# Two-layer cross-attention block with expert attention and routed gated feed-forward

A Trainium2 kernel in raw Bass, and a series of changes to it. Each change is traced through the code, then its result is given.

Five engine programs run side by side, and only the counts of named semaphores order them. SP loads the inputs except kv, which ACT loads, and stores the two halves of outT. PE, ACT and DVE walk one step counter s below LAST = 103, and inside a step the b loop starts each block's stage at a fixed offset such as 4 * b + 5. From step F4 = 71 the feed-forward part works through 28 chunks, 14 per half: PE's up, ACT's silu, DVE's hidden, a split of the hidden values into hhi and hlo, and PE's down, which sums three products per chunk into PB[6] for the first half and PB[5] for the second. When a half's down_done count is complete, its bank is copied into outT.

## The inputs

The reference program's inputs, by name, type and shape:

~~~text
x: float32 [8, 128, 128]
ctx_1024: float32 [8, 128, 128]
L0_xattn_wqg: float32 [128]
L0_xattn_bqg: float32 [128]
L0_xattn_wkg: float32 [128]
L0_xattn_bkg: float32 [128]
L0_xattn_wvg: float32 [128]
L0_xattn_bvg: float32 [128]
L0_xattn_wql: float32 [128]
L0_xattn_bql: float32 [128]
L0_xattn_wkl: float32 [128]
L0_xattn_bkl: float32 [128]
L0_xattn_wvl: float32 [128]
L0_xattn_bvl: float32 [128]
L0_xattn_wp: float32 [128]
L0_xattn_bp: float32 [128]
L0_ffn_sim_matrix: float32 [128, 16]
L0_ffn_gates: float32 [16]
L0_ffn_q_proj: float32 [16, 128, 64]
L0_ffn_k_proj: float32 [16, 128, 64]
L0_ffn_v_proj: float32 [16, 128, 64]
L0_ffn_o_proj: float32 [16, 64, 128]
L1_xattn_Wk: float32 [128, 128]
L1_xattn_bk: float32 [128]
L1_xattn_Wq: float32 [128, 128]
L1_xattn_bq: float32 [128]
L1_xattn_Wc: float32 [128, 128]
L1_xattn_bc: float32 [128]
L1_ffn_Wg: float32 [128, 8]
L1_ffn_W1: float32 [8, 128, 176]
L1_ffn_W2: float32 [8, 128, 176]
L1_ffn_W3: float32 [8, 176, 128]
L1_ffn_Ws1: float32 [128, 352]
L1_ffn_Ws2: float32 [128, 352]
L1_ffn_Ws3: float32 [352, 128]
~~~

## The kernel

This version passes the check below. Parts that the changes do not touch are left out, as marked.

~~~python
import math
from contextlib import ExitStack
import concourse.bass as bass
from concourse import mybir
F32 = mybir.dt.float32
F32R = mybir.dt.float32r
BF16 = mybir.dt.bfloat16
I32 = mybir.dt.int32
ALU = mybir.AluOpType
ACT = mybir.ActivationFunctionType
AX = mybir.AxisListType
NB = 8
T = 128
C = 128
H0, D0 = 4, 32
E0, HD = 16, 64
H1, D1 = 16, 8
E1, HID = 8, 176
HS = 2 * HID
HALF = NB // 2
EPS = 1e-5
NEG = -1e30
RUP = HS + E1 * HID
NSHARED = HS // 128
NROUTED = E1 * HID // 128
NCH = NSHARED + NROUTED + 1
S0_SCALE = C ** -0.5
A_SCALE = HD ** -0.5
S1_SCALE = D1 ** -0.5
Q3 = 4 * NB + 3
F4 = Q3 + 4 * NB + 4
LAST = F4 + 2 * NCH + 4
ON_POOL = 2 * NCH - 2
WQG, BQG, WQL, BQL, WVG, BVG, WVL, BVL, WP = range(9)
R_BP, R_BC, R_BK, R_BQ = range(4)
def bc(ap, axis, n):
    a = ap.unsqueeze(axis)
    shape = list(a.shape)
    shape[axis] = n
    return a.to_broadcast(shape)
def diag(tile, start):
    a = tile.rearrange("p h c -> p (h c)")
    return bass.AP(a.tensor, a.offset + start, [list(a.ap[0]), [128 + D1, 8], [1, D1]])
def build(nc, x_d, ctx_d, ctxT_d, cols_d, rows_d, kv_d, wattn_d, wqkv_d, wo_d, wa_d, wb_d, wdn_d, wg_d, out_d):
    starts, ends = {}, {}
    with ExitStack() as ctx:
        def sb(name, shape, dt=F32):
            t = ctx.enter_context(nc.sbuf_tensor(name, shape, dt))
            ends[name] = nc.sbuf_base
            starts[name] = nc.sbuf_base - math.prod(shape[1:]) * mybir.dt.size(dt)
            return t
        def over(name, shape, dt, under, skip=0):
            at = starts[under] + skip
            assert at + math.prod(shape[1:]) * mybir.dt.size(dt) <= ends[under]
            return nc.alloc_sbuf_tensor_at(name, shape, dt, offset=at)
        def sem(name):
            return ctx.enter_context(nc.semaphore(name))
# ... lines 58 to 161 left out
        PB = [ctx.enter_context(nc.psum_tensor(f"bank{i}", [128, 512], F32)) for i in range(8)]
# ... lines 163 to 207 left out
        whi_ready = sem("whi_ready"); wlo_ready = sem("wlo_ready"); wdlo_ready = sem("wdlo_ready"); down_done = sem("down_done");
        out_ready = sem("out_ready"); stored = sem("stored")
        def bs(hf):
            return slice(HALF * hf, HALF * hf + HALF)
        def head_rows(h):
            return slice(D0 * h, D0 * h + D0)
        def chunk_rows(ch):
            return min(128, RUP - 128 * ch)
        def is_routed(k):
            return NSHARED <= k % NCH < NSHARED + NROUTED
        def n_routed(k):
            return NROUTED * (k // NCH) + min(max(k % NCH + 1 - NSHARED, 0), NROUTED)
        def routed_chunk(r):
            return (r - 1) // NROUTED * NCH + NSHARED + (r - 1) % NROUTED
        def tail(hf):
            return Q3 + 4 * (HALF * hf + HALF - 1) + 15
        def score_bank(u):
            return (0, 2, 7)[u % 3]
        def key_bank(hf):
            return 0 if hf else 5
        def turned_key_bank(b):
            return (6, 7, 5, 2, 3, 2, 0, 7)[b]
        def query_bank(b):
            return 7 if b < HALF else 6
        def pv_bank(b):
            return 4 if b % 2 == 0 else 5
        def router_bank(hf):
            return 5 if hf else 6
        def weights_in(hf):
            return tail(hf) + 9
        def b_read(eng, k):
            if is_routed(k):
                eng.wait_ge(prod_ready, n_routed(k))
            else:
                eng.wait_ge(hid_ready, k + 1)
        block = ctx.enter_context(nc.Block())
        @block.sync
        def _(sp):
            sp.dma_start(xr[:, bs(0), :], x_d[:, bs(0), :]).then_inc(ld_x[0], 16)
            sp.dma_start(colsim[:, :], cols_d).then_inc(ld_vec, 16)
            sp.dma_start(rowv[:, :], rows_d.partition_broadcast(128)).then_inc(ld_vec, 16)
            sp.dma_start(cx[:, bs(0), :], ctx_d[:, bs(0), :]).then_inc(ld_ctx[0], 16)
            sp.dma_start(xr[:, bs(1), :], x_d[:, bs(1), :]).then_inc(ld_x[1], 16)
            sp.dma_start(cx[:, bs(1), :], ctx_d[:, bs(1), :]).then_inc(ld_ctx[1], 16)
            sp.dma_start(cxT[:, :], ctxT_d).then_inc(ld_ctxT, 16)
            sp.dma_start(wattn[:, :, :], wattn_d).then_inc(ld_attn, 16)
            sp.dma_start(wqkv[:, :, :], wqkv_d).then_inc(ld_qkv, 16)
            sp.dma_start(wo[:, :, :], wo_d).then_inc(ld_o, 16)
            sp.dma_start(wa[:, :], wa_d).then_inc(ld_up, 16)
            sp.dma_start(wb[:, :], wb_d).then_inc(ld_up, 16)
            sp.dma_start(wg[:, :], wg_d).then_inc(ld_up, 16)
            full = RUP // 128
            sp.dma_start(wdn[:, 0:full, :], wdn_d[0:full * 128, :].rearrange("(k p) c -> p k c", p=128)).then_inc(ld_dn, 16)
            sp.dma_start(wdn[0:RUP - full * 128, full, :], wdn_d[full * 128:RUP, :]).then_inc(ld_dn, 16)
            for hf in range(2):
                sp.wait_ge(out_ready, hf + 1)
                sp.dma_start(out_d[:, 512 * hf:512 * hf + 512], outT[:, hf, :]).then_inc(stored, 16)
            sp.wait_ge(stored, 32)
        @block.gpsimd
        def _(pool):
            steps = [0]
            def link(ins):
                steps[0] += 1
                ins.then_inc(pool_step, 1)
                pool.wait_ge(pool_step, steps[0])
            link(nc.gpsimd.memset(ident[:, :], 0.0))
            nc.gpsimd.affine_select(out=ident[:, :], in_=ident[:, :], compare_op=ALU.not_equal, fill=1.0, base=0,
                                    pattern=[[-1, 128]], channel_multiplier=1).then_inc(c_id, 1)
            nc.gpsimd.memset(m16[:, :], -0.5).then_inc(c_pool, 1)
            nc.gpsimd.iota(orderi[:, :], [[-1, E0]], base=E0, channel_multiplier=0).then_inc(c_pool, 1)
            def power(dst, src, signal):
                nc.gpsimd.tensor_tensor(dst, src, m16[:, 0:src.shape[1]], ALU.pow).then_inc(signal, 1)
            def rstd_of(n, k, b0, b1):
                pool.wait_ge(ve_ready, n)
                power(rstd[:, k, b0:b1], ve[:, k, b0:b1], rstd_ready)
            pool.wait_ge(c_pool, 2)
            rstd_of(1, 0, 0, HALF)
            rstd_of(2, 0, HALF, NB)
            nc.gpsimd.memset(ex[:, :, :], 0.0).then_inc(zeroed, 1)
            pool.wait_ge(ld_vec, 16 * 6)
            def add_bp(hf):
                pool.wait_ge(xn1_ready, hf + 1)
                nc.gpsimd.tensor_tensor(xr[:, bs(hf), :], xr[:, bs(hf), :], bc(rows[:, R_BP, :], 1, HALF), ALU.add).then_inc(xbp_ready, 1)
            def low_keys(hf):
                pool.wait_ge(khi_ready, hf + 1)
                nc.gpsimd.tensor_tensor(ksp[:, :, 1:4:2, :], bc(kf[:, hf, :].rearrange("p (g c) -> p g c", c=32), 2, 2),
                                        ksp[:, :, 0:4:2, :], ALU.subtract).then_inc(ksp_ready, 1)
            add_bp(0)
            nc.gpsimd.memset(parts[:, :, :], 0.0).then_inc(zeroed, 1)
            link(nc.gpsimd.memset(causal[:, :], 0.0))
            nc.gpsimd.affine_select(out=causal[:, :], in_=causal[:, :], compare_op=ALU.is_ge, fill=NEG, base=0,
                                    pattern=[[-1, T]], channel_multiplier=1).then_inc(c_pool, 1)
            add_bp(1)
            low_keys(0)
            pool.wait_ge(ssq_ready, 1)
            power(sim2[:, :], sim2[:, :], simr_ready)
            for hf in range(2):
                rstd_of(3 + hf, 1, HALF * hf, HALF * hf + HALF)
                pool.wait_ge(hn_ready, hf + 1)
                power(rhn[:, bs(hf)], hn[:, bs(hf)], rhn_ready)
                if hf == 0:
                    low_keys(1)
            pool.wait_ge(ksT_ps, NB)
            nc.gpsimd.memset(wparts[:, :, :], 0.0).then_inc(zeroed, 1)
            link(nc.gpsimd.memset(vm[:, :, :, :], 0.0))
            for p in range(2):
                for g in range(2):
                    ins = nc.gpsimd.memset(diag(vm[:, p, 8 * g:8 * g + 8, :], 64), 1.0)
            link(ins)
            def fill_vm(b):
                if b >= 2:
                    pool.wait_ge(pv_done, 4 * (b - 1))
                for g in range(2):
                    ins = nc.gpsimd.tensor_copy(diag(vm[:, b % 2, 8 * g:8 * g + 8, :], 0),
                                                cx[:, b, 64 * g:64 * g + 64].rearrange("p (h i) -> p h i", i=D1))
                ins.then_inc(vm_ready, 1)
            def mask_k(b):
                pool.wait_ge(ks_ready, b + 1)
                if b >= 2:
                    pool.wait_ge(s3_ready, 4 * (b - 1))
                for g in range(4):
                    ins = nc.gpsimd.tensor_tensor(km[:, b % 2, g, :, :], bc(ks[:, b, g, :].bitcast(F32), 1, 4),
                                                  bc(hmask[:, :], 2, T), ALU.mult)
                ins.then_inc(km_ready, 1)
            def add_bc(b):
                pool.wait_ge(xn3_ready, b + 1)
                nc.gpsimd.tensor_tensor(xr[:, b, :], xr[:, b, :], rows[:, R_BC, :], ALU.add).then_inc(xbc_ready, 1)
            pool.wait_ge(ld_ctx[0], 16)
            pool.wait_ge(ld_ctx[1], 16)
            pool.wait_ge(c_part, 1)
            for b in range(NB):
                rstd_of(5 + b, 2, b, b + 1)
# ... lines 340 to 345 left out
            def low_part(dst, src, hi):
                return nc.gpsimd.tensor_tensor(dst, src, hi.bitcast(F32), ALU.subtract)
            def split_x4(hf):
                cols4 = slice(512 * hf, 512 * hf + 512)
                pool.wait_ge(x4hi_ready, hf + 1)
                low_part(x4lo[:, cols4], xn4T[:, cols4], x4hi[:, cols4]).then_inc(x4lo_ready, 1)
            def split_up(ch):
                c = slice(128 * ch, 128 * ch + chunk_rows(ch))
                pool.wait_ge(whi_ready, ch + 1)
                low_part(walo[:, c], wa[:, c], wahi[:, c])
                low_part(wblo[:, c], wb[:, c], wbhi[:, c]).then_inc(wlo_ready, 1)
            def split_hidden(k):
                n = chunk_rows(k % NCH)
                pool.wait_ge(hhi_ready, k + 1)
                if k >= 3:
                    pool.wait_ge(down_done, k - 2)
                low_part(hlo[0:n, k % 3, :], hid[0:n, k % 2, :], hhi[0:n, k % 3, :]).then_inc(hlo_ready, 1)
            for s in range(Q3, LAST):
                for b in range(NB):
# ... lines 365 to 378 left out
        def _(act):
# ... lines 380 to 387 left out
            def exp_channels(hf):
                act.wait_ge(sc_ready, hf + 1)
                nc.scalar.activation(sc2[:, hf, :, :, :], sc[:, hf, :, :, :], ACT.Exp, scale=S0_SCALE).then_inc(sce_ready, 1)
            def take_xn2T(hf):
                act.wait_ge(xn2T_ps, hf + 1)
                nc.scalar.activation(xn2T[:, bs(hf), :].rearrange("p b t -> p (b t)"), PB[6 + hf][:, :], ACT.Copy).then_inc(xn2T_ready, 1)
            def gate_exp(hf):
                act.wait_ge(gin_ready, hf + 1)
                nc.scalar.activation(gex[:, 0:HALF, :], gin[:, 0:HALF, :], ACT.Exp).then_inc(gex_ready, 1)
            def take_rwT(hf):
                act.wait_ge(rwT_ps, hf + 1)
                nc.scalar.activation(rwT[:, bs(hf), :].rearrange("p b t -> p (b t)"), PB[7 if hf else 3][:, 0:256].bitcast(BF16), ACT.Copy).then_inc(rwT_ready, 1)
            def high_keys(hf):
                act.wait_ge(kf_ready, hf + 1)
                if hf == 1:
                    act.wait_ge(ksT_ps, HALF)
                nc.scalar.activation(ksp[:, :, 0:4:2, :].bitcast(F32R), bc(kf[:, hf, :].rearrange("p (g c) -> p g c", c=32), 2, 2),
                                     ACT.Copy).then_inc(khi_ready, 1)
            def take_ks(b):
                act.wait_ge(ksT_ps, b + 1)
                nc.scalar.activation(ks[:, b, :, :].rearrange("p g t -> p (g t)"), PB[turned_key_bank(b)][:, :], ACT.Copy).then_inc(ks_ready, 1)
            exp_channels(0)
            act.wait_ge(c_part, 1)
            nc.scalar.activation(identb[:, :], ident[:, :], ACT.Copy)
            high_keys(0)
            nc.scalar.activation(sel[:, :, :], bc(part16[:, :], 2, 128), ACT.Copy).then_inc(c_sel, 1)
            exp_channels(1)
            for b in range(HALF):
                take_ks(b)
            take_xn2T(0)
            nc.scalar.activation(sel2[:, :, :, :].rearrange("p r j d -> p (r j) d"), bc(part16[:, :], 2, HD), ACT.Copy)
            nc.scalar.activation(selw[:, :, :], bc(part8[:, :], 2, HID), ACT.Copy).then_inc(c_sel, 1)
            high_keys(1)
            take_ks(4)
# ... lines 422 to 426 left out
            def take_qkv(b):
                act.wait_ge(qkv_done, 4 * b + 4)
                if b >= 2:
                    act.wait_ge(aT_ps, b - 1)
                bank = PB[0 if b % 2 == 0 else 2]
                nc.scalar.activation(qk[:, b % 2, :], bank[:, 0:2 * HD], ACT.Copy)
                nc.scalar.activation(v2[:, b % 2, :, :], bc(bank[:, 2 * HD:3 * HD], 1, 2), ACT.Copy).then_inc(qk_ready, 1)
            def take_qkT(b):
                act.wait_ge(qkT_ps, b + 1)
                if b >= 2:
                    act.wait_ge(s2_ps, b - 1)
                nc.scalar.activation(qkT[:, b % 2, :, :].rearrange("p a t -> p (a t)"), PB[1][0:HD, 0:2 * T], ACT.Copy).then_inc(qkT_ready, 1)
            def exp2(b):
                act.wait_ge(s2_ready, b + 1)
# ... lines 441 to 445 left out
            def take_pT(b):
                act.wait_ge(pT2_ps, b + 1)
                if b >= 2:
                    act.wait_ge(aT_ps, b - 1)
                nc.scalar.activation(pT2[:, b % 2, :], PB[3][:, 0:T], ACT.Copy).then_inc(pT2_ready, 1)
            def take_aT(b):
                act.wait_ge(aT_ps, b + 1)
                if b >= 2:
                    act.wait_ge(mix_ready, 2 * (b - 1))
                nc.scalar.activation(aT[:, b % 2, :], PB[3][:, 0:T], ACT.Copy).then_inc(aT_ready, 1)
            def take_xn3T(b):
                act.wait_ge(xn3T_ps, b + 1)
                if b >= 1:
                    act.wait_ge(qp_ready, b)
                nc.scalar.activation(xn3T[:, :], PB[query_bank(b)][:, 0:T], ACT.Copy).then_inc(xn3T_ready, 1)
            def take_qs(b):
                act.wait_ge(qsT_ps, b + 1)
                nc.scalar.activation(qs[:, b, :, :].rearrange("p g t -> p (g t)"), PB[query_bank(b)][:, :], ACT.Copy).then_inc(qs_ready, 1)
            def exp3(u):
                act.wait_ge(mx3_ready, u + 1)
# ... lines 466 to 471 left out
            def take_exT(v):
                act.wait_ge(exT_ps, v + 1)
                if v >= 4:
                    act.wait_ge(pv_done, v - 3)
                nc.scalar.activation(exT[:, v % 4, :], PB[1 if v % 2 == 0 else 3][:, :], ACT.Copy).then_inc(exT_ready, 1)
            def take_xn4T(hf):
                act.wait_ge(xn4T_ps, hf + 1)
                nc.scalar.activation(xn4T[:, 512 * hf:512 * hf + 512], PB[router_bank(hf)][:, :], ACT.Copy).then_inc(xn4T_ready, 1)
                act.wait_ge(xn4T_ready, hf + 1)
                nc.scalar.activation(x4hi[:, 512 * hf:512 * hf + 512], xn4T[:, 512 * hf:512 * hf + 512], ACT.Copy).then_inc(x4hi_ready, 1)
            def high_weights(ch):
                n = chunk_rows(ch)
                c = slice(128 * ch, 128 * ch + n)
                if ch == 0:
# ... lines 486 to 488 left out
                    act.wait_ge(s3_ready, 4 * NB)
                nc.scalar.activation(wahi[:, c], wa[:, c], ACT.Copy)
                nc.scalar.activation(wbhi[:, c], wb[:, c], ACT.Copy)
                nc.scalar.activation(wdhi[0:n, ch, :], wdn[0:n, ch, :], ACT.Copy).then_inc(whi_ready, 1)
            def high_hidden(k):
                n = chunk_rows(k % NCH)
                act.wait_ge(hid_ready, k + 1)
                if k >= 3:
                    act.wait_ge(down_done, k - 2)
                nc.scalar.activation(hhi[0:n, k % 3, :], hid[0:n, k % 2, :], ACT.Copy).then_inc(hhi_ready, 1)
            def router_exp(hf):
                act.wait_ge(rin_ready, hf + 1)
                nc.scalar.activation(gex[:, 0:HALF, 0:E1], gin[:, 0:HALF, 0:E1], ACT.Exp).then_inc(rex_ready, 1)
            def take_wT(hf):
                act.wait_ge(wT_ps, hf + 1)
                nc.scalar.activation(wT[:, 512 * hf:512 * hf + 512], PB[router_bank(hf)][:, 0:256].bitcast(BF16), ACT.Copy).then_inc(wT_ready, 1)
            def silu(k):
                act.wait_ge(up_ready, k + 1)
                if k >= 2:
                    b_read(act, k - 2)
                n = chunk_rows(k % NCH)
                nc.scalar.activation(gated[0:n, k % 2, :], PB[0 if k % 2 == 0 else 2][0:n, :], ACT.Silu).then_inc(gated_ready, 1)
            def result(hf):
                act.wait_ge(down_done, NCH * (hf + 1))
                nc.scalar.activation(outT[:, hf, :], PB[5 if hf else 6][:, :], ACT.Copy).then_inc(out_ready, 1)
            for s in range(LAST):
                if s - F4 in (NCH + 3, 2 * NCH + 3):
                    result(0 if s - F4 == NCH + 3 else 1)
                if s == 2:
                    take_xn2T(1)
                if s == 12:
                    take_rwT(1)
                for b in reversed(range(NB)):
                    if s == 4 * b + 4:
                        take_qkv(b)
                    if s == 4 * b + 5:
                        take_qkT(b)
                    if s == 4 * b + 7:
                        exp2(b)
                    if s == 4 * b + 9:
                        take_pT(b)
                    if s == 4 * b + 10:
                        take_aT(b)
                    if s == 4 * b + 16:
                        take_xn3T(b)
# ... lines 534 to 541 left out
                for hf in range(2):
                    if s == tail(hf):
                        take_xn4T(hf)
                    if s == tail(hf) + 5:
                        router_exp(hf)
                    if s == weights_in(hf):
# ... lines 548 to 555 left out
        def _(dve):
            steps = [0]
            def link(ins):
                steps[0] += 1
                ins.then_inc(dve_step, 1)
                dve.wait_ge(dve_step, steps[0])
            V = nc.vector
# ... lines 563 to 570 left out
            def normalise(dst, k, b0, b1, n, signal):
                dve.wait_ge(rstd_ready, n)
                for b in range(b0, b1):
                    ins = V.tensor_scalar(dst[:, b, :], xr[:, b, :], mv[:, k, b, 0:1], rstd[:, k, b:b + 1],
                                          ALU.subtract, ALU.mult)
                ins.then_inc(signal, 1)
            def greatest(l, vi, e, n):
                link(V.tensor_reduce(gv[:, vi, 0:n], l, AX.X, ALU.max))
                link(V.tensor_tensor(ga[:, 0:n, 0:e], l, bc(gv[:, vi, 0:n], 2, e), ALU.is_equal))
            def earliest(f, vi, e, n):
                link(V.tensor_tensor(ga[:, 0:n, 0:e], ga[:, 0:n, 0:e], bc(order[:, E0 - e:E0], 1, n), ALU.mult))
                link(V.tensor_reduce(gv[:, vi, 0:n], ga[:, 0:n, 0:e], AX.X, ALU.max))
                link(V.tensor_tensor(f, ga[:, 0:n, 0:e], bc(gv[:, vi, 0:n], 2, e), ALU.is_equal))
# ... lines 584 to 595 left out
            def weigh(e, n, mask):
                p = rw[:, 0:n, 0:e]
                link(V.tensor_tensor(p, gex[:, 0:n, 0:e], mask, ALU.mult))
                link(V.tensor_reduce(gv[:, 4, 0:n], p, AX.X, ALU.add))
                link(V.reciprocal(gv[:, 5, 0:n], gv[:, 4, 0:n]))
                link(V.tensor_tensor(p, p, bc(gv[:, 5, 0:n], 2, e), ALU.mult))
# ... lines 602 to 625 left out
            V.tensor_scalar(kb[:, 1, :], kv[:, 3, :], float(T), None, ALU.mult)
            V.tensor_tensor(sim2[:, :], sim, sim, ALU.mult).then_inc(sim2_ready, 1)
            def key_terms(hf):
                dve.wait_ge(k1_ready, hf + 1)
# ... lines 630 to 658 left out
            def key_bias(hf):
                dve.wait_ge(kp_ready, hf + 1)
                V.tensor_tensor(kf[:, hf, :].rearrange("p (b c) -> p b c", c=C), PB[key_bank(hf)][:, :].rearrange("p (b c) -> p b c", c=C),
                                        bc(rows[:, R_BK, :], 1, HALF), ALU.add).then_inc(kf_ready, 1)
# ... lines 663 to 670 left out
            def turn_heads(hf):
                w = sc[:, hf, :, :, :].rearrange("p v i e -> p (v i) e")
                for h in range(H0):
                    r = head_rows(h)
                    ins = V.transpose(bd[r, hf, :, :, r].rearrange("p v i e -> p (v i) e"), w[r, :, :])
                ins.then_inc(bd_ready, 1)
# ... lines 677 to 683 left out
            def norms(hf):
                n = hn[:, bs(hf)]
                link(V.tensor_tensor(n, rstd[:, 1, bs(hf)], rstd[:, 1, bs(hf)], ALU.mult))
                link(V.scalar_tensor_tensor(out=n, in0=n, scalar=float(C), in1=mv[:, 1, bs(hf), 1], op0=ALU.mult, op1=ALU.mult))
                V.tensor_scalar(n, n, 1e-24, None, ALU.max).then_inc(hn_ready, 1)
# ... lines 689 to 722 left out
            dve.wait_ge(simsum_ready, 1)
            V.tensor_scalar(sim2[:, :], PB[7][:, 0:E0], 1e-24, None, ALU.max).then_inc(ssq_ready, 1)
            key_terms(1)
            channel_scores(1)
# ... lines 727 to 732 left out
            norms(0)
            dve.wait_ge(simr_ready, 1)
            V.tensor_tensor(simn[:, :], sim, sim2[:, :], ALU.mult).then_inc(simn_ready, 1)
            turn_heads(1)
            key_bias(1)
            for step in range(7):
                gate(0, step)
            def scale_hidden(i):
                b, q = i // 4, i % 4
                dve.wait_ge(rb_ready, i + 1)
                if i >= 8:
                    dve.wait_ge(qkv_done, i - 7)
                V.tensor_tensor(hm[:, b % 2, 4 * q:4 * q + 4, :], bc(xn2T[:, b, :], 1, 4),
                                PB[4 if i % 2 == 0 else 6][:, :].rearrange("p (e t) -> p e t", e=4), ALU.mult).then_inc(hm_ready, 1)
            def split(src, dst, hi, lo):
                s4 = bc(src[:, :].rearrange("p (g c) -> p g c", g=4), 2, 2)
                link(V.tensor_copy(dst[:, :, hi, :].bitcast(F32R), s4))
                return V.tensor_tensor(dst[:, :, lo, :], s4, dst[:, :, hi, :], ALU.subtract)
# ... lines 751 to 757 left out
            def softmax2_max(b):
                dve.wait_ge(s2_ps, b + 1)
                V.tensor_tensor_reduce(s2[:, b % 2, :], PB[1][:, 0:T], causal[:, :], 1.0, NEG, ALU.add, ALU.max,
                                       mx2[:, b:b + 1]).then_inc(s2_ready, 1)
                dve.wait_ge(s2_ready, b + 1)
                V.tensor_scalar(nmx2[:, b:b + 1], mx2[:, b:b + 1], -A_SCALE, None, ALU.mult).then_inc(nmx_ready, 1)
            def softmax2_norm(b):
                dve.wait_ge(p2_ready, b + 1)
                link(V.reciprocal(rden2[:, b:b + 1], den2[:, b:b + 1]))
                V.tensor_scalar(pn[:, b % 2, :], pn[:, b % 2, :], rden2[:, b:b + 1], None, ALU.mult).then_inc(pn_ready, 1)
# ... lines 768 to 774 left out
            def after_mixture(b):
                dve.wait_ge(o_ready, b + 1)
                V.tensor_tensor(xr[:, b, :], xr[:, b, :], PB[5][:, 0:C], ALU.add).then_inc(x2_ready, 1)
                dve.wait_ge(x2_ready, b + 1)
                stats(2, b, b + 1)
            def softmax3(u):
                b, g = u // 4, u % 4
                bank = PB[score_bank(u)][:, :].rearrange("p (j k) -> p j k", j=4)
                dve.wait_ge(s3_ready, u + 1)
                V.tensor_reduce(mx3[:, u % 8, :], bank, AX.X, ALU.max, negate=True).then_inc(mx3_ready, 1)
# ... lines 785 to 793 left out
            def after_attention(b):
                dve.wait_ge(c_ready, b + 1)
                dve.wait_ge(xbc_ready, b + 1)
                V.tensor_tensor(xr[:, b, :], xr[:, b, :], PB[pv_bank(b)][:, 0:C], ALU.add).then_inc(x3_ready, 1)
                dve.wait_ge(x3_ready, b + 1)
                stats(3, b, b + 1)
            def route(hf, step):
                if step == 0:
                    dve.wait_ge(rt_ps, hf + 1)
                    V.tensor_copy(lg[:, 0:HALF, 0:E1], PB[router_bank(hf)][:, 0:HALF * E1].rearrange("p (b e) -> p b e", e=E1)).then_inc(rt_used, 1)
                    dve.wait_ge(rt_used, hf + 1)
                two_best(E1, HALF, step)
                if step == 3:
                    V.tensor_tensor(gin[:, 0:HALF, 0:E1], lg[:, 0:HALF, 0:E1], bc(gv[:, 0, 0:HALF], 2, E1), ALU.subtract).then_inc(rin_ready, 1)
            def route_weights(hf, step):
                if step == 0:
                    dve.wait_ge(rex_ready, hf + 1)
                    weigh(E1, HALF, f1[:, 0:HALF, 0:E1])
                if step == 1:
                    dve.wait_ge(zeroed, 3)
                    three_parts(E1, HALF, wparts, HALF * hf).then_inc(wparts_ready, 1)
            def hidden(k):
                ch = k % NCH
                n = chunk_rows(ch)
                bank = PB[7 if k % 2 == 0 else 1][0:n, :]
                dve.wait_ge(gated_ready, k + 1)
                if k >= 2:
                    dve.wait_ge(hlo_ready, k - 1)
                if not is_routed(k):
                    V.tensor_tensor(hid[0:n, k % 2, :], gated[0:n, k % 2, :], bank, ALU.mult).then_inc(hid_ready, 1)
                    return
                V.tensor_tensor(hid[:, k % 2, :], gated[:, k % 2, :], bank, ALU.mult).then_inc(prod_ready, 1)
                dve.wait_ge(prod_ready, n_routed(k))
                V.tensor_tensor(hid[:, k % 2, :], hid[:, k % 2, :], PB[3 if n_routed(k) % 2 == 1 else 4][:, :], ALU.mult).then_inc(hid_ready, 1)
            def low_down(ch):
                n = chunk_rows(ch)
                dve.wait_ge(whi_ready, ch + 1)
                V.tensor_tensor(wdlo[0:n, ch, :], wdn[0:n, ch, :], wdhi[0:n, ch, :].bitcast(F32), ALU.subtract).then_inc(wdlo_ready, 1)
            def low_hidden(k):
                n = chunk_rows(k % NCH)
                dve.wait_ge(hhi_ready, k + 1)
                dve.wait_ge(down_done, k - 2)
                dve.wait_ge(hlo_ready, k)
                V.tensor_tensor(hlo[0:n, k % 3, :], hid[0:n, k % 2, :], hhi[0:n, k % 3, :].bitcast(F32), ALU.subtract).then_inc(hlo_ready, 1)
            scale_hidden(0)
            scale_hidden(1)
            dve.wait_ge(c_pool, 3)
            for s in range(LAST):
                for b in reversed(range(NB)):
                    if s == 4 * b + 7:
                        softmax2_max(b)
                    if s == 4 * b + 8:
                        softmax2_norm(b)
                    if s == 4 * b + 11:
                        mix(b, 0)
                    if s == 4 * b + 12:
                        mix(b, 1)
                    if s == 4 * b + 14:
                        after_mixture(b)
                    if s == 4 * b + 15:
                        normalise(xna, 2, b, b + 1, 5 + b, xn3_ready)
# ... lines 855 to 875 left out
                        normalise(xnb, 3, b, b + 1, 5 + NB + b, xn4_ready)
                for hf in range(2):
                    if 0 <= s - tail(hf) - 1 < 4:
                        route(hf, s - tail(hf) - 1)
                    if 0 <= s - tail(hf) - 6 < 2:
                        route_weights(hf, s - tail(hf) - 6)
                if 0 <= s - F4 + 2 < NCH:
                    low_down(s - F4 + 2)
                if 0 <= s - F4 < 2 * NCH:
                    hidden(s - F4)
                if ON_POOL <= s - F4 - 1 < 2 * NCH:
                    low_hidden(s - F4 - 1)
        @block.tensor
        def _(pe):
            mm = nc.tensor.matmul
            tr = nc.tensor.transpose
            pe.wait_ge(c_ones, 1)
            def sum_keys(hf):
                pe.wait_ge(ld_ctx[hf], 16)
                for i in range(HALF):
                    b = HALF * hf + i
                    for h in range(H0):
                        r = head_rows(h)
                        last = mm(PB[1 + 2 * hf][r, D0 * i:D0 * i + D0], ones[:, 0:D0], cx[:, b, r], start=True, stop=True)
                last.then_inc(k1_ready, 1)
# ... lines 901 to 912 left out
            pe.wait_ge(sim2_ready, 1)
            mm(PB[7][:, 0:E0], ones[:, :], sim2[:, :], start=True, stop=True).then_inc(simsum_ready, 1)
            def project_keys(hf):
                if hf == 0:
# ... lines 917 to 945 left out
            def turn_x2(hf):
                pe.wait_ge(ks_ready, NB if hf else 1)
                pe.wait_ge(xn2_ready, hf + 1)
                for i in range(HALF):
                    last = tr(PB[6 + hf][:, T * i:T * i + T], xnb[:, HALF * hf + i, :], ident[:, :])
                last.then_inc(xn2T_ps, 1)
            def gate_logits(hf):
                pe.wait_ge(x1_ready, 2) if hf else pe.wait_ge(k1_used, 1)
                pe.wait_ge(xn2T_ready, hf + 1)
                for i in range(HALF):
                    last = mm(PB[5 if hf else 1][:, E0 * i:E0 * i + E0], xn2T[:, HALF * hf + i, :], simn[:, :], start=True, stop=True)
                last.then_inc(lg_ps, 1)
            def turn_rw(hf):
                pe.wait_ge(xn2T_ready, 2) if hf else pe.wait_ge(ks_ready, 5)
                pe.wait_ge(parts_ready, hf + 1)
                for i in range(HALF):
                    last = tr(PB[7 if hf else 3][:, 0:256].bitcast(BF16)[:, T * i:T * i + T], parts[:, HALF * hf + i, :], identb[:, :])
                last.then_inc(rwT_ps, 1)
# ... lines 964 to 1003 left out
            def turn_qk(b):
                pe.wait_ge(s2_ready, b) if b >= 1 else pe.wait_ge(lg_used, 1)
                pe.wait_ge(qk_ready, b + 1)
                tr(PB[1][0:HD, 0:T], qk[:, b % 2, 0:HD], ident[:, :])
                tr(PB[1][0:HD, T:2 * T], qk[:, b % 2, HD:2 * HD], ident[:, :]).then_inc(qkT_ps, 1)
            def scores2(b):
                pe.wait_ge(qkT_ready, b + 1)
                mm(PB[1][:, 0:T], qkT[:, b % 2, 0, :], qkT[:, b % 2, 1, :], start=True, stop=True).then_inc(s2_ps, 1)
            def turn_p(b):
                pe.wait_ge(aT_ready, b) if b >= 1 else pe.wait_ge(rwT_ready, 1)
                pe.wait_ge(pn_ready, b + 1)
                tr(PB[3][:, 0:T], pn[:, b % 2, :], ident[:, :]).then_inc(pT2_ps, 1)
            def attend2(b):
                pe.wait_ge(pT2_ready, b + 1)
                mm(PB[3][:, 0:T], v2[:, b % 2, :, :].rearrange("p j d -> p (j d)"), pT2[:, b % 2, :], start=True, stop=True).then_inc(aT_ps, 1)
# ... lines 1019 to 1044 left out
            def project_q(b):
                pe.wait_ge(xn3T_ready, b + 1)
                mm(PB[query_bank(b)][:, 0:C], xn3T[:, :], wattn[:, 1, :], start=True, stop=True).then_inc(qp_ready, 1)
            def turn_q(b):
                pe.wait_ge(qsp_ready, b + 1)
                for g in range(4):
                    last = tr(PB[query_bank(b)][:, T * g:T * g + T], qsp[:, g, :, :].rearrange("p a c -> p (a c)"), ident[:, :])
                last.then_inc(qsT_ps, 1)
# ... lines 1053 to 1092 left out
            def project_c(b):
                pe.wait_ge(yT_ready, b + 1)
                mm(PB[pv_bank(b)][:, 0:C], yT[:, b % 2, :], wattn[:, 2, :], start=True, stop=True).then_inc(c_ready, 1)
            def turn_x4(hf):
                pe.wait_ge(x3_ready, NB) if hf else pe.wait_ge(qs_ready, NB)
                pe.wait_ge(xn4_ready, HALF * hf + HALF)
                for i in range(HALF):
                    last = tr(PB[router_bank(hf)][:, T * i:T * i + T], xnb[:, HALF * hf + i, :], ident[:, :])
                last.then_inc(xn4T_ps, 1)
# ... lines 1102 to 1115 left out
            def up(k):
# ... lines 1117 to 1120 left out
                def three(bank, hi, lo):
                    for j, (w, x) in enumerate(((hi, x4hi), (hi, x4lo), (lo, x4hi))):
                        last = mm(bank[0:n, :], w[:, c0:c0 + n], x[:, cols4], start=(j == 0), stop=(j == 2))
                    return last
                if k < 2:
                    pe.wait_ge(ex_ready, 4 * NB)
# ... lines 1127 to 1136 left out
                if is_routed(k):
                    r = n_routed(k)
                    if r == 2:
                        pe.wait_ge(x3_ready, NB - 1)
                    if r >= 3:
                        pe.wait_ge(hid_ready, routed_chunk(r - 2) + 1)
                    pe.wait_ge(wT_ready, hf + 1)
                    last = mm(PB[3 if r % 2 == 1 else 4][:, :], selw[:, :, :].rearrange("p e j -> p (e j)")[:, c0 - 128 * NSHARED:c0 - 128 * NSHARED + 128],
                              wT[:, 512 * hf:512 * hf + 512], start=True, stop=True)
                last.then_inc(up_ready, 1)
            def down(k):
                hf, ch = k // NCH, k % NCH
                n = chunk_rows(ch)
                bank = PB[5 if hf else 6]
                pe.wait_ge(hhi_ready, k + 1)
                if ch == 0:
                    pe.wait_ge(wT_ready, hf + 1)
                if hf == 0:
                    pe.wait_ge(wdlo_ready, ch + 1)
                for j, (w, h) in enumerate(((wdhi, hhi), (wdlo, hhi), (wdhi, hlo))):
                    if j == 2:
                        pe.wait_ge(hlo_ready, k + 1)
                    last = mm(bank[:, :], w[0:n, ch, :], h[0:n, k % 3, :], start=(ch == 0 and j == 0), stop=(ch == NCH - 1 and j == 2))
                last.then_inc(down_done, 1)
                if ch == 0:
                    pe.wait_ge(x3_ready, HALF * (hf + 1))
                    for i in range(HALF):
                        mm(bank[:, T * i:T * i + T], xr[:, HALF * hf + i, :], ident[:, :], start=False, stop=False)
            spread(0)
            spread(1)
            for s in range(LAST):
                if s == 2:
                    turn_x2(1)
                if s == 3:
                    gate_logits(1)
                if s == 12:
                    turn_rw(1)
                if s < Q3:
                    for b in reversed(range(NB)):
                        if s == 4 * b + 5:
                            turn_qk(b)
                        if s == 4 * b + 6:
                            scores2(b)
                        if s == 4 * b + 9:
                            turn_p(b)
                        if s == 4 * b + 10:
                            attend2(b)
                        if s == 4 * b + 11:
                            spread_pairs(b, 0)
                        if s == 4 * b + 12:
                            spread_pairs(b, 1)
                        if s == 4 * b + 13:
                            project_o(b)
                        if s == 4 * b + 16:
                            turn_x3(b)
                        if s == 4 * b + 17:
                            project_q(b)
                        if s == 4 * b + 19:
                            turn_q(b)
                if s >= Q3:
                    for b in reversed(range(NB)):
                        if s == 4 * b + 5:
                            turn_qk(b)
                        if s == 4 * b + 6:
                            scores2(b)
                        if s == 4 * b + 9:
                            turn_p(b)
                        if s == 4 * b + 10:
                            attend2(b)
                        if s == 4 * b + 11:
                            spread_pairs(b, 0)
                        if s == 4 * b + 12:
                            spread_pairs(b, 1)
# ... lines 1210 to 1230 left out
                for hf in range(2):
                    if s == tail(hf):
                        turn_x4(hf)
                    if s == tail(hf) + 1:
                        router(hf)
                    if s == weights_in(hf):
                        turn_w(hf)
                if 0 <= s - F4 < 2 * NCH:
                    up(s - F4)
                if 0 <= s - F4 - 3 < 2 * NCH:
                    down(s - F4 - 3)
def kernel(**inputs):
    import numpy as np
    import concourse.bacc as bacc
    from concourse.bass_utils import run_bass_kernel_spmd
    a = {k: np.asarray(v) for k, v in inputs.items()}
    xa, fa, xb, fb = "L0_xattn_", "L0_ffn_", "L1_xattn_", "L1_ffn_"
    ctx = a["ctx_1024"]
    kvecs = np.stack([a[xa + n] for n in ("wkg", "bkg", "wkl", "bkl")])
    first = 128 * NSHARED
    laid = {
        "x": a["x"].transpose(1, 0, 2),
        "ctx": ctx.transpose(1, 0, 2),
        "ctxT": ctx.reshape(NB * T, C).T,
        "cols": np.stack([a[xa + n] for n in ("wqg", "bqg", "wql", "bql", "wvg", "bvg", "wvl", "bvl", "wp")] + list(a[fa + "sim_matrix"].T), axis=1),
        "rows": np.concatenate([a[xa + "bp"], a[xb + "bc"], a[xb + "bk"], a[xb + "bq"], a[fa + "gates"]]),
        "kv": kvecs.reshape(4, H0, D0).transpose(1, 0, 2).reshape(H0, 4 * D0),
        "wattn": np.stack([a[xb + n].T for n in ("Wk", "Wq", "Wc")], axis=1),
        "wqkv": np.concatenate([a[fa + n] for n in ("q_proj", "k_proj", "v_proj")], axis=2).transpose(1, 0, 2),
        "wo": a[fa + "o_proj"].reshape(E0 // 2, 2 * HD, C).transpose(1, 0, 2),
        "wa": np.concatenate([a[fb + "Ws1"][:, :first], a[fb + "W1"].transpose(1, 0, 2).reshape(C, E1 * HID), a[fb + "Ws1"][:, first:]], axis=1),
        "wb": np.concatenate([a[fb + "Ws2"][:, :first], a[fb + "W2"].transpose(1, 0, 2).reshape(C, E1 * HID), a[fb + "Ws2"][:, first:]], axis=1),
        "wdn": np.concatenate([a[fb + "Ws3"][:first], a[fb + "W3"].reshape(E1 * HID, C), a[fb + "Ws3"][first:]], axis=0),
        "wg": a[fb + "Wg"],
    }
    nc = bacc.Bacc("TRN2", target_bir_lowering=False, num_devices=1)
    arrays, args = {}, []
    for name, v in laid.items():
        v = np.ascontiguousarray(v)
        arrays[f"{name}_dram"] = v
        args.append(nc.dram_tensor(f"{name}_dram", v.shape, mybir.dt.from_np(v.dtype), kind="ExternalInput").ap())
    out = nc.dram_tensor("out_dram", (C, NB * T), F32, kind="ExternalOutput").ap()
    build(nc, *args, out)
    r = run_bass_kernel_spmd(nc, [arrays], core_ids=[0])
    return np.ascontiguousarray(r.results[0]["out_dram"].reshape(C, NB, T).transpose(1, 2, 0))
~~~

## The check

Each version is built for the chip and then run in the instruction-level simulator with its race detector on. The run must end, and the outputs must be finite and agree with the reference within bounds. A version can fail by a data race (a PSUM bank conflict among them), a semaphore race, a deadlock, NaN or inf, wrong values, a read of memory that it has not written, or a refusal by the build. The simulator fills memory that was never written with NaN and refuses most reads of bytes that still belong to an earlier tile.

## Change 1, to the kernel above

~~~diff
--- before.py
+++ after.py
@@ -260,7 +260,7 @@
             sp.dma_start(wdn[:, 0:full, :], wdn_d[0:full * 128, :].rearrange("(k p) c -> p k c", p=128)).then_inc(ld_dn, 16)
             sp.dma_start(wdn[0:RUP - full * 128, full, :], wdn_d[full * 128:RUP, :]).then_inc(ld_dn, 16)
             for hf in range(2):
-                sp.wait_ge(out_ready, hf + 1)
+                sp.wait_ge(out_ready, 2 * (hf + 1))
                 sp.dma_start(out_d[:, 512 * hf:512 * hf + 512], outT[:, hf, :]).then_inc(stored, 16)
             sp.wait_ge(stored, 32)
         @block.gpsimd
@@ -510,7 +510,7 @@
                 nc.scalar.activation(gated[0:n, k % 2, :], PB[0 if k % 2 == 0 else 2][0:n, :], ACT.Silu).then_inc(gated_ready, 1)
             def result(hf):
                 act.wait_ge(down_done, NCH * (hf + 1))
-                nc.scalar.activation(outT[:, hf, :], PB[5 if hf else 6][:, :], ACT.Copy).then_inc(out_ready, 1)
+                nc.scalar.activation(outT[:, hf, 2 * T:4 * T], PB[5 if hf else 6][:, 2 * T:4 * T], ACT.Copy).then_inc(out_ready, 1)
             for s in range(LAST):
                 if s - F4 in (NCH + 3, 2 * NCH + 3):
                     result(0 if s - F4 == NCH + 3 else 1)
@@ -518,7 +518,7 @@
                     take_xn2T(1)
                 if s == 12:
                     take_rwT(1)
-                for b in reversed(range(NB)):
+                for b in range(NB):
                     if s == 4 * b + 4:
                         take_qkv(b)
                     if s == 4 * b + 5:
@@ -835,11 +835,14 @@
                 dve.wait_ge(down_done, k - 2)
                 dve.wait_ge(hlo_ready, k)
                 V.tensor_tensor(hlo[0:n, k % 3, :], hid[0:n, k % 2, :], hhi[0:n, k % 3, :].bitcast(F32), ALU.subtract).then_inc(hlo_ready, 1)
+            def result(hf):
+                dve.wait_ge(down_done, NCH * (hf + 1))
+                V.tensor_copy(outT[:, hf, 0:2 * T], PB[5 if hf else 6][:, 0:2 * T]).then_inc(out_ready, 1)
             scale_hidden(0)
             scale_hidden(1)
             dve.wait_ge(c_pool, 3)
             for s in range(LAST):
-                for b in reversed(range(NB)):
+                for b in range(NB):
                     if s == 4 * b + 7:
                         softmax2_max(b)
                     if s == 4 * b + 8:
@@ -885,6 +888,8 @@
                     hidden(s - F4)
                 if ON_POOL <= s - F4 - 1 < 2 * NCH:
                     low_hidden(s - F4 - 1)
+                if s - F4 in (NCH + 3, 2 * NCH + 3):
+                    result(0 if s - F4 == NCH + 3 else 1)
         @block.tensor
         def _(pe):
             mm = nc.tensor.matmul
@@ -1172,7 +1177,7 @@
                 if s == 12:
                     turn_rw(1)
                 if s < Q3:
-                    for b in reversed(range(NB)):
+                    for b in range(NB):
                         if s == 4 * b + 5:
                             turn_qk(b)
                         if s == 4 * b + 6:
@@ -1194,7 +1199,7 @@
                         if s == 4 * b + 19:
                             turn_q(b)
                 if s >= Q3:
-                    for b in reversed(range(NB)):
+                    for b in range(NB):
                         if s == 4 * b + 5:
                             turn_qk(b)
                         if s == 4 * b + 6:
~~~

The copy of each half's result into outT is split by columns between ACT and DVE, with SP waiting for twice the out_ready count, and the b loops of ACT, DVE and PE now run forward. Two things are to be checked: whether out_ready at 2 * (hf + 1) proves both column halves of outT[:, hf, :] written, and whether the forward order leaves no engine waiting on work queued behind another's wait.

ACT's and DVE's `result(hf)` each write 256 of the 512 columns of `outT[:, hf, :]`, and each adds one to out_ready. Four increments meet SP's waits for 2 and 4, so the totals fit.

In the forward loops, `turn_qk(b)` at step 4b+5 needs `take_qkv(b)` from 4b+4 and `softmax2_max(b-1)` from 4b+3. `turn_p(b)` at 4b+9 needs `softmax2_norm(b)` from 4b+8. ACT's `take_qkT(b)` and `take_pT(b)` wait on PE calls of their own step, so these orders close no circle.

For hf = 1 both copies wait for down_done at 28 and then read PB[5] on all 128 partitions, ACT columns 256 to 511, DVE columns 0 to 255. They stand at step F4 + 31. DVE's last wait on ACT is hhi_ready 28 in `low_hidden(27)`, and down(27) needed that count before ACT's copy could start. Only SP awaits out_ready, so nothing orders the two reads. The Trainium skill's page "PSUM — Partial Sum Buffer" counts two engines reading one bank and quadrant as a collision, even at disjoint columns.

Verdict: it fails with a data race.

Result: the version failed with a data race.

~~~text
PsumBankConflict: PSUM bank conflict (core 0): Activation READ(bank5) and the earlier DVE READ(bank5) both use PSUM bank 5, partitions 0-31, and nothing orders them: the earlier instruction is DVE instruction #539 and engine Activation is only synchronized with DVE instructions through #538. Two engines may not access one 2048-byte PSUM bank within the same 32-partition quadrant at the same time, reads included and whether or not their bytes overlap (here partitions 0-127 on DVE and 0-127 on Activation): the bank is one single-ported RAM per partition and the hardware does not arbitrate. On trn2 the NEFF runs to completion and NRT reports TRAINIUM_NC_ERROR_TYPE_PSUM_COLLISION (NRT_EXEC_COMPLETED_WITH_ERR, code 1004), a colliding read can return corrupted data and a colliding Activation or DVE write is mostly dropped; measured for every pairing of a PE write, an Activation read or write and a DVE read or write in one block, clean across quadrants and across banks. Order the two with a semaphore wait, or put them on different banks. (neuron-cc's scheduler fences such pairs, in a pass concourse does not run; Tile serializes the accesses to each PSUM bank.)
[cut]
~~~

## Change 2, to the kernel above

This one passes the check and is taken as given; some later changes start from it.

~~~diff
--- before.py
+++ after.py
@@ -518,7 +518,7 @@
                     take_xn2T(1)
                 if s == 12:
                     take_rwT(1)
-                for b in reversed(range(NB)):
+                for b in range(NB):
                     if s == 4 * b + 4:
                         take_qkv(b)
                     if s == 4 * b + 5:
@@ -839,7 +839,7 @@
             scale_hidden(1)
             dve.wait_ge(c_pool, 3)
             for s in range(LAST):
-                for b in reversed(range(NB)):
+                for b in range(NB):
                     if s == 4 * b + 7:
                         softmax2_max(b)
                     if s == 4 * b + 8:
@@ -1148,14 +1148,12 @@
                 hf, ch = k // NCH, k % NCH
                 n = chunk_rows(ch)
                 bank = PB[5 if hf else 6]
-                pe.wait_ge(hhi_ready, k + 1)
+                pe.wait_ge(hlo_ready, k + 1)
                 if ch == 0:
                     pe.wait_ge(wT_ready, hf + 1)
                 if hf == 0:
                     pe.wait_ge(wdlo_ready, ch + 1)
-                for j, (w, h) in enumerate(((wdhi, hhi), (wdlo, hhi), (wdhi, hlo))):
-                    if j == 2:
-                        pe.wait_ge(hlo_ready, k + 1)
+                for j, (w, h) in enumerate(((wdhi, hhi), (wdhi, hlo), (wdlo, hhi))):
                     last = mm(bank[:, :], w[0:n, ch, :], h[0:n, k % 3, :], start=(ch == 0 and j == 0), stop=(ch == NCH - 1 and j == 2))
                 last.then_inc(down_done, 1)
                 if ch == 0:
@@ -1172,7 +1170,7 @@
                 if s == 12:
                     turn_rw(1)
                 if s < Q3:
-                    for b in reversed(range(NB)):
+                    for b in range(NB):
                         if s == 4 * b + 5:
                             turn_qk(b)
                         if s == 4 * b + 6:
@@ -1194,7 +1192,7 @@
                         if s == 4 * b + 19:
                             turn_q(b)
                 if s >= Q3:
-                    for b in reversed(range(NB)):
+                    for b in range(NB):
                         if s == 4 * b + 5:
                             turn_qk(b)
                         if s == 4 * b + 6:
~~~

## Change 3, to the kernel above

~~~diff
--- before.py
+++ after.py
@@ -518,7 +518,7 @@
                     take_xn2T(1)
                 if s == 12:
                     take_rwT(1)
-                for b in reversed(range(NB)):
+                for b in range(NB):
                     if s == 4 * b + 4:
                         take_qkv(b)
                     if s == 4 * b + 5:
@@ -839,7 +839,7 @@
             scale_hidden(1)
             dve.wait_ge(c_pool, 3)
             for s in range(LAST):
-                for b in reversed(range(NB)):
+                for b in range(NB):
                     if s == 4 * b + 7:
                         softmax2_max(b)
                     if s == 4 * b + 8:
@@ -1194,7 +1194,7 @@
                         if s == 4 * b + 19:
                             turn_q(b)
                 if s >= Q3:
-                    for b in reversed(range(NB)):
+                    for b in range(NB):
                         if s == 4 * b + 5:
                             turn_qk(b)
                         if s == 4 * b + 6:
@@ -1247,7 +1247,6 @@
     xa, fa, xb, fb = "L0_xattn_", "L0_ffn_", "L1_xattn_", "L1_ffn_"
     ctx = a["ctx_1024"]
     kvecs = np.stack([a[xa + n] for n in ("wkg", "bkg", "wkl", "bkl")])
-    first = 128 * NSHARED
     laid = {
         "x": a["x"].transpose(1, 0, 2),
         "ctx": ctx.transpose(1, 0, 2),
@@ -1258,9 +1257,9 @@
         "wattn": np.stack([a[xb + n].T for n in ("Wk", "Wq", "Wc")], axis=1),
         "wqkv": np.concatenate([a[fa + n] for n in ("q_proj", "k_proj", "v_proj")], axis=2).transpose(1, 0, 2),
         "wo": a[fa + "o_proj"].reshape(E0 // 2, 2 * HD, C).transpose(1, 0, 2),
-        "wa": np.concatenate([a[fb + "Ws1"][:, :first], a[fb + "W1"].transpose(1, 0, 2).reshape(C, E1 * HID), a[fb + "Ws1"][:, first:]], axis=1),
-        "wb": np.concatenate([a[fb + "Ws2"][:, :first], a[fb + "W2"].transpose(1, 0, 2).reshape(C, E1 * HID), a[fb + "Ws2"][:, first:]], axis=1),
-        "wdn": np.concatenate([a[fb + "Ws3"][:first], a[fb + "W3"].reshape(E1 * HID, C), a[fb + "Ws3"][first:]], axis=0),
+        "wa": np.concatenate([a[fb + "Ws1"], a[fb + "W1"].transpose(1, 0, 2).reshape(C, E1 * HID)], axis=1),
+        "wb": np.concatenate([a[fb + "Ws2"], a[fb + "W2"].transpose(1, 0, 2).reshape(C, E1 * HID)], axis=1),
+        "wdn": np.concatenate([a[fb + "Ws3"], a[fb + "W3"].reshape(E1 * HID, C)], axis=0),
         "wg": a[fb + "Wg"],
     }
     nc = bacc.Bacc("TRN2", target_bir_lowering=False, num_devices=1)
~~~

The b loops of ACT, DVE and PE's s >= Q3 branch now run forward, and the host packs all shared columns ahead of the expert ones in wa, wb and wdn. Two things are to be checked: whether each chunk's columns match what is_routed and selw assume of it, and whether PE's reversed s < Q3 order meets no circular wait with ACT and DVE.

`is_routed(k)` holds for chunks 2 to 12, columns 256 to 1663, and `up` takes their routing weights from selw at `c0 - 128 * NSHARED`, so column 256 + j gets the weight of expert j // 176. The host now places all HS = 352 shared columns first. Columns 256 to 351 are shared, yet chunk 2 multiplies them by expert 0's weight. Unit i of expert e sits at j = 176e + i + 96, so units 80 to 175 of experts 0 to 6 receive expert e + 1's weight. Expert 7's last 96 units fall into chunk 13, which is not routed and stays unweighted. wdn shifts alike, so each product still meets its own row, but the units named here carry the wrong weight.

At step 33 PE in descending order runs `turn_qk(7)`, then `turn_p(6)`; ACT runs `take_pT(6)`, then `take_qkT(7)`. PE's waits are met by ACT's steps 32 and 30 and DVE's steps 31 and 32, none by ACT's step 33. No circle closes there. The kernel ends with wrongly weighted hidden values in every token.

Verdict: it gives wrong values.

Result: the version gave wrong values.

~~~text
output 0 (8, 128, 128): relative error 5.560e-01 (under 2e-2 is asked for); farthest at (7, 46, 123): 20.478317260742188 for -4.971615791320801
~~~

## Change 4, on top of change 2

This one passes the check and is taken as given; a later change starts from it.

~~~diff
--- before.py
+++ after.py
@@ -30,7 +30,7 @@
 Q3 = 4 * NB + 3
 F4 = Q3 + 4 * NB + 4
 LAST = F4 + 2 * NCH + 4
-ON_POOL = 2 * NCH - 2
+ON_POOL = 2 * NCH - 1
 WQG, BQG, WQL, BQL, WVG, BVG, WVL, BVL, WP = range(9)
 R_BP, R_BC, R_BK, R_BQ = range(4)
 def bc(ap, axis, n):
@@ -508,12 +508,7 @@
                     b_read(act, k - 2)
                 n = chunk_rows(k % NCH)
                 nc.scalar.activation(gated[0:n, k % 2, :], PB[0 if k % 2 == 0 else 2][0:n, :], ACT.Silu).then_inc(gated_ready, 1)
-            def result(hf):
-                act.wait_ge(down_done, NCH * (hf + 1))
-                nc.scalar.activation(outT[:, hf, :], PB[5 if hf else 6][:, :], ACT.Copy).then_inc(out_ready, 1)
             for s in range(LAST):
-                if s - F4 in (NCH + 3, 2 * NCH + 3):
-                    result(0 if s - F4 == NCH + 3 else 1)
                 if s == 2:
                     take_xn2T(1)
                 if s == 12:
@@ -835,6 +830,9 @@
                 dve.wait_ge(down_done, k - 2)
                 dve.wait_ge(hlo_ready, k)
                 V.tensor_tensor(hlo[0:n, k % 3, :], hid[0:n, k % 2, :], hhi[0:n, k % 3, :].bitcast(F32), ALU.subtract).then_inc(hlo_ready, 1)
+            def result(hf):
+                dve.wait_ge(down_done, NCH * (hf + 1))
+                V.tensor_copy(outT[:, hf, :], PB[5 if hf else 6][:, :]).then_inc(out_ready, 1)
             scale_hidden(0)
             scale_hidden(1)
             dve.wait_ge(c_pool, 3)
@@ -885,6 +883,8 @@
                     hidden(s - F4)
                 if ON_POOL <= s - F4 - 1 < 2 * NCH:
                     low_hidden(s - F4 - 1)
+                if s - F4 in (NCH + 3, 2 * NCH + 3):
+                    result(0 if s - F4 == NCH + 3 else 1)
         @block.tensor
         def _(pe):
             mm = nc.tensor.matmul
~~~

## Change 5, on top of change 4

~~~diff
--- before.py
+++ after.py
@@ -234,7 +234,7 @@
         def router_bank(hf):
             return 5 if hf else 6
         def weights_in(hf):
-            return tail(hf) + 9
+            return tail(hf) + 8
         def b_read(eng, k):
             if is_routed(k):
                 eng.wait_ge(prod_ready, n_routed(k))
@@ -293,14 +293,14 @@
                 nc.gpsimd.tensor_tensor(ksp[:, :, 1:4:2, :], bc(kf[:, hf, :].rearrange("p (g c) -> p g c", c=32), 2, 2),
                                         ksp[:, :, 0:4:2, :], ALU.subtract).then_inc(ksp_ready, 1)
             add_bp(0)
+            add_bp(1)
+            low_keys(0)
+            pool.wait_ge(ssq_ready, 1)
+            power(sim2[:, :], sim2[:, :], simr_ready)
             nc.gpsimd.memset(parts[:, :, :], 0.0).then_inc(zeroed, 1)
             link(nc.gpsimd.memset(causal[:, :], 0.0))
             nc.gpsimd.affine_select(out=causal[:, :], in_=causal[:, :], compare_op=ALU.is_ge, fill=NEG, base=0,
                                     pattern=[[-1, T]], channel_multiplier=1).then_inc(c_pool, 1)
-            add_bp(1)
-            low_keys(0)
-            pool.wait_ge(ssq_ready, 1)
-            power(sim2[:, :], sim2[:, :], simr_ready)
             for hf in range(2):
                 rstd_of(3 + hf, 1, HALF * hf, HALF * hf + HALF)
                 pool.wait_ge(hn_ready, hf + 1)
~~~

The weights_in step moves one earlier, and Pool runs add_bp(1), low_keys(0) and the sim2 power before it clears parts and builds causal. Two things are to be checked: whether the wparts that turn_w reads come from DVE work that does not depend on later PE steps, and whether xn1_ready, khi_ready and ssq_ready can be reached before Pool's second zeroed signal.

tail is 62 and 78, so `weights_in` gives steps 70 and 86. DVE runs `route_weights(hf, 1)`, which raises wparts_ready, at steps 69 and 85, ahead of any `hidden` of that step. For hf = 1 the chunk work in front of it ends with `hidden(13)` at step 84. That needs `up(13)`, PE step 84, and hlo_ready 12, whose `split_hidden(11)` needs `down(8)`, PE step 82. For hf = 0 step 69 precedes `up(0)` at 71. The wparts thus hang on PE steps below 70 and 86. The first routed chunks of each half, `up(2)` at 73 and `up(16)` at 87, still come after `turn_w`.

Pool's `add_bp(1)`, `low_keys(0)` and power await xn1_ready 2, khi_ready 1 and ssq_ready 1. In the version it starts from all three already stood in front of simr_ready, so none needs work behind DVE's `dve.wait_ge(simr_ready, 1)`. simn, the gate logits built on it, the `gate(0, step)` calls and `dve.wait_ge(c_pool, 3)` all lie behind that wait. Clearing parts and building causal after the power therefore holds up none of the three signals.

Verdict: it passes the check.

Result: the version passed the check.

## Change 6, on top of change 2

~~~diff
--- before.py
+++ after.py
@@ -293,14 +293,14 @@
                 nc.gpsimd.tensor_tensor(ksp[:, :, 1:4:2, :], bc(kf[:, hf, :].rearrange("p (g c) -> p g c", c=32), 2, 2),
                                         ksp[:, :, 0:4:2, :], ALU.subtract).then_inc(ksp_ready, 1)
             add_bp(0)
+            add_bp(1)
+            low_keys(0)
+            pool.wait_ge(ssq_ready, 1)
+            power(sim2[:, :], sim2[:, :], simr_ready)
             nc.gpsimd.memset(parts[:, :, :], 0.0).then_inc(zeroed, 1)
             link(nc.gpsimd.memset(causal[:, :], 0.0))
             nc.gpsimd.affine_select(out=causal[:, :], in_=causal[:, :], compare_op=ALU.is_ge, fill=NEG, base=0,
                                     pattern=[[-1, T]], channel_multiplier=1).then_inc(c_pool, 1)
-            add_bp(1)
-            low_keys(0)
-            pool.wait_ge(ssq_ready, 1)
-            power(sim2[:, :], sim2[:, :], simr_ready)
             for hf in range(2):
                 rstd_of(3 + hf, 1, HALF * hf, HALF * hf + HALF)
                 pool.wait_ge(hn_ready, hf + 1)
@@ -1148,12 +1148,14 @@
                 hf, ch = k // NCH, k % NCH
                 n = chunk_rows(ch)
                 bank = PB[5 if hf else 6]
-                pe.wait_ge(hlo_ready, k + 1)
+                pe.wait_ge(hhi_ready, k + 1)
                 if ch == 0:
                     pe.wait_ge(wT_ready, hf + 1)
                 if hf == 0:
                     pe.wait_ge(wdlo_ready, ch + 1)
-                for j, (w, h) in enumerate(((wdhi, hhi), (wdhi, hlo), (wdlo, hhi))):
+                for j, (w, h) in enumerate(((wdhi, hhi), (wdlo, hhi), (wdhi, hlo))):
+                    if j == 2:
+                        pe.wait_ge(hlo_ready, k + 1)
                     last = mm(bank[:, :], w[0:n, ch, :], h[0:n, k % 3, :], start=(ch == 0 and j == 0), stop=(ch == NCH - 1 and j == 2))
                 last.then_inc(down_done, 1)
                 if ch == 0:
~~~

Pool runs add_bp(1), low_keys(0) and the sim2 power before it clears parts and builds causal, and down returns to waiting for hhi_ready first and hlo_ready before its third product. Two things are to be checked: whether xn1_ready, khi_ready and ssq_ready can be reached before Pool's second zeroed signal, and whether each product in down follows the wait that covers its operands.

Pool awaits xn1_ready 2 in `add_bp(1)`, khi_ready 1 in `low_keys(0)` and ssq_ready 1 for the power, now ahead of the memset of parts. The version it starts from already had these three waits in front of the power that raises simr_ready, and DVE's `dve.wait_ge(simr_ready, 1)` was met, so their producers need nothing behind that line. Behind it DVE writes simn, PE's `gate_logits` multiplies by simn, and DVE runs `gate(0, step)` to get the weights that parts carries. causal is awaited later still, by `dve.wait_ge(c_pool, 3)`. The second zeroed signal comes later on Pool but closes no circle.

In `down`, products one and two read hhi behind `pe.wait_ge(hhi_ready, k + 1)`. Product three is the only reader of hlo and stands behind `pe.wait_ge(hlo_ready, k + 1)` at j == 2. wdlo_ready at ch + 1 covers wdlo, and also wdhi, since `low_down(ch)` awaits whi_ready ch + 1 before it subtracts. For hf == 1 the weights are those that PE already awaited in the first half. Every operand is covered.

Verdict: it passes the check.

Result: the version passed the check.
